# A change to a kernel

A Trainium2 kernel in raw Bass. Each change is traced through the code before it is run; then its result is given, and at the end why.

## The inputs

From the reference program:

~~~python
kernel_name = 'mk_adaln_attn_ffn_d1_seqx_r8_3db5d1'
~~~

The reference program's inputs, by name, type and shape:

~~~text
x: float32 [128, 32, 512]
itok_B_0_15: int32 [128]
itok_B_78_3631: int32 [128]
L0_cond_weights: float32 [16, 32, 32]
L0_attn_Wq: float32 [4096, 512]
L0_attn_Wkr: float32 [512, 512]
L0_attn_Wdk: float32 [512, 512]
L0_attn_Wupk: float32 [512, 512]
L0_attn_Wupv: float32 [1024, 512]
L0_attn_Wo: float32 [512, 4096]
L0_cond2_log_dt: float32 [32]
L0_cond2_C: float32 [32, 64, 2]
L0_cond2_log_A_real: float32 [32, 64]
L0_cond2_A_imag: float32 [32, 64]
L0_cond2_D: float32 [32]
L0_ffn_W: float32 [512, 512]
L0_ffn_b: float32 [512]
L0_ffn_A: float32 [512, 32]
L0_ffn_Bmat: float32 [32, 512]
L0_ffn_LiMEs: float32 [8, 32]
~~~

## The kernel

This version passes the check below. Parts that the changes do not touch are left out, as marked.

~~~python
from contextlib import ExitStack
import math
import numpy as np
import concourse.bass as bass
from concourse import mybir
F32 = mybir.dt.float32
F32R = mybir.dt.float32r
I32 = mybir.dt.int32
ALU = mybir.AluOpType
ACT = mybir.ActivationFunctionType
AX = mybir.AxisListType
P = 128
BATCH, SEQ, DM = 128, 32, 512
TOK = BATCH * SEQ
KB = DM // P
KVH, GRP, HD = 8, 4, 128
CH = 512
BCH = CH // SEQ
QTOK = 1024
NQ = TOK // QTOK
# ... lines 21 to 23 left out
NE, RANK = 8, 32
NC_, NF_ = 16, 32
# ... lines 26 to 40 left out
C_ID = C_MASK + SEQ
# ... lines 42 to 66 left out
    return c
NCH = TOK // CH
HQ = GRP * CH
class Shared:
    pass
def shared(nc, ctx):
    def sb(name, shape, dt=F32):
        return ctx.enter_context(nc.sbuf_tensor(name, shape, dt))
# ... lines 75 to 82 stand in the diff
    sh.xt = flat[:, 0:2 * HQ].rearrange("p (t f) -> p t f", f=DM)
    sh.stage = flat[:, 2 * HQ:3 * HQ].rearrange("p (b j n) -> p b j n", b=2, j=2)
    sh.qT = flat[:, 3 * HQ:4 * HQ].rearrange("p (g t) -> p g t", g=GRP)
    sh.swapped = flat[:, 4 * HQ:4 * HQ + 5 * CH].rearrange("p (i t) -> p i t", i=5)
    sh.kT, sh.vT, sh.sc = (flat[:, 4 * HQ + i * CH:4 * HQ + (i + 1) * CH] for i in (5, 6, 7))
    sh.zrow = flat[0:SEQ, 4 * HQ + 5 * CH:4 * HQ + 5 * CH + P]
    sh.kern = flat[0:NC_, 4 * HQ + 6 * CH:4 * HQ + 8 * CH].rearrange("p (h c) -> p h c", c=NF_)
    sh.acc = sh.x2[:, NCH - 2:, :, :]
    sh.cst_in, sh.len_in = sem("cst_in"), sem("len_in")
    sh.x_in, sh.bdc_in = sem("x_in"), sem("bdc_in")
    sh.stage_in = [sem("stage_in0"), sem("stage_in1")]
    sh.w_lo_done = sem("w_lo_done")
# ... lines 95 to 100 stand in the diff
    for i in range(2):
        sp.dma_start(sh.xt[:, 4 * i:4 * i + 4, :],
                     io["x_tok"][bass.ds(q * QTOK + i * 512, 512), :].rearrange("(t p) f -> p t f", p=P))\
          .then_inc(sh.x_in, 16)
def load_cond(sp, scratch, sh, q):
    for b in range(4):
        sp.dma_start(sh.bdc[32 * b:32 * b + 32, :, 32 * b:32 * b + 32],
                     scratch["wg"].rearrange("(t b) (c d) -> b c t d", b=4, c=SEQ)
                     [b, :, bass.ds(q * (QTOK // P), QTOK // P), :]).then_inc(sh.bdc_in, 16)
def load_queries(sp, io, sh, kind, place, head):
    src = io["wqT"].rearrange("(k p) (m n) -> p k m n", p=P, n=GRP * HD)[
        :, 2 * kind:2 * kind + 2, bass.ds(head, 1), :]
    sp.dma_start(sh.stage[:, place % 2, :, :].unsqueeze(2), src).then_inc(sh.stage_in[place % 2], 16)
def load_toeplitz(sp, scratch, sh, dst, s, i):
    base = scratch["kpad"][bass.ds(s, 1), 0:DM]
    src = bass.AP(tensor=base.tensor, offset=base.offset, ap=[[1, P], [1, DM]])
    sp.dma_start(dst, src).then_inc(sh.toep_in[i], 16)
def weights_and_ssm(nc, io, scratch, sh):
    with ExitStack() as ctx:
        def sb(name, shape, dt=F32):
            return ctx.enter_context(nc.sbuf_tensor(name, shape, dt))
        def sem(name):
            return ctx.enter_context(nc.semaphore(name))
        cst = sh.cst
        wdk = sb("a_wdk", [P, KB, DM])
        wupk = sb("a_wupk", [P, KB, DM])
# ... lines 127 to 152 left out
        pg = ctx.enter_context(nc.psum_tensor("a_pg", [P, 2, 512], F32))
        cst_in, ssm_in, cond_in = sh.cst_in, sem("a_ssm_in"), sem("a_cond_in")
# ... lines 155 to 174 left out
        def _(sp):
            sp.dma_start(cst[:], io["consts"]).then_inc(cst_in, 16)
            sp.dma_start(condi[:], io["cond"].partition_broadcast(NST)).then_inc(cond_in, 16)
# ... lines 178 to 183 left out
            for n, name in ((0, "log_A_real"), (2, "A_imag"), (3, "C_re"), (4, "C_im")):
                for half in range(2):
                    sp.dma_start(par[half * NSTATE:(half + 1) * NSTATE, n, :], io[name]).then_inc(ssm_in, 16)
            sp.dma_start(par[:, 1, :], io["log_dt"].partition_broadcast(P)).then_inc(ssm_in, 16)
            sp.dma_start(dskip[:], io["D"].rearrange("(a h) -> a h", a=1)).then_inc(ssm_in, 16)
            load_keys(1)
            sp.dma_start(wupv[:], io["wupvT"].rearrange("(c p) n -> p c n", p=P)).then_inc(wupv_in, 16)
            sp.dma_start(wcond[:], io["w_cond"]).then_inc(wcond_in, 16)
            sp.dma_start(wkr[:], io["wkrT"].rearrange("(c p) n -> p c n", p=P)).then_inc(wkr_in, 16)
            sp.wait_ge(wg_ready, 2)
            sp.dma_start(scratch["wg"], wg[:]).then_inc(wg_out, 16)
            load_tokens(sp, io, sh, 0)
            for kind in range(2):
                sp.wait_ge(sh.w_lo_done, 2 * kind + 1)
# ... lines 198 to 200 left out
            sp.dma_start(sh.lens_i[:], io["length"].partition_broadcast(P)).then_inc(sh.len_in, 16)
            for m in range(KB):
                sp.wait_ge(unfolded, KB + 2 * (m + 1))
                sp.wait_ge(roped, m + 1)
                sp.dma_start(scratch["wkv"][m], wkv[:, m, :, :]).then_inc(wkv_out, 16)
            sp.wait_ge(zeroed, 1)
            sp.dma_start(scratch["kpad"][:, 0:P - 1], zrow[:, 0:P - 1]).then_inc(sh.kpad_out, 16)
# ... lines 208 to 212 left out
        def _(pool):
            pool.memset(sh.stage[:, 0, 0, 0:1], 0.0).then_inc(sh.w_lo_done, 1)
            pool.memset(sh.bdc[:], 0.0).then_inc(sh.w_lo_done, 1)
            pool.memset(sh.stage[:, 1, 0, 0:1], 0.0).then_inc(sh.w_lo_done, 1)
# ... lines 217 to 222 left out
        def _(act):
# ... lines 224 to 227 left out
            for m in range(KB):
                act.wait_ge(folded, m + 1)
                act.activation(wkv[:, m, :, 0:HD].rearrange("p h (a r) -> p h a r", a=2)[:, :, :, 32:64],
                               pe[m][:].rearrange("p (h a r) -> p h a r", h=KVH, a=2), ACT.Copy).then_inc(unfolded, 1)
            for j in range(2):
                act.wait_ge(gathered, j + 1)
                act.activation(wg[:, j * 512:(j + 1) * 512], pg[:, j, :], ACT.Copy).then_inc(wg_ready, 1)
            for i in range(2 * KB):
# ... lines 236 to 239 left out
                act.activation(wkv[:, i // 2, 4 * (i % 2):4 * (i % 2) + 4, HD:2 * HD],
                               pe[(KB + i) % 6][:].rearrange("p (h d) -> p h d", h=4), ACT.Copy).then_inc(unfolded, 1)
        @block.tensor
        def _(t):
# ... lines 244 to 249 left out
            def fold(bank, m, w, blocks):
                for c in blocks:
                    mm = t.matmul(bank, wdk[:, c, m * P:(m + 1) * P], w[:, c, :], start=c == 0, stop=c == KB - 1)
                return mm
            for half in range(2):
                t.wait_ge(keys_in[half], 32)
                for m in range(KB):
                    mm = fold(pe[m][:], m, wupk, range(2 * half, 2 * half + 2))
                    if half:
                        mm.then_inc(folded, 1)
# ... lines 260 to 268 left out
            for h in range(SEQ):
                mm = t.matmul(pg[0:NC_, h // 16, (h % 16) * NF_:(h % 16 + 1) * NF_], lft[:, h, :], rgt[:, h, :],
                              start=True, stop=True)
            mm.then_inc(kernel_mm, 1)
        @block.vector
        def _(v):
            done = [0]
            def then(ins):
                done[0] += 1
                ins.then_inc(chain, 1)
                v.wait_ge(chain, done[0])
            def mul(out, a, b):
                then(v.tensor_tensor(out, a, b, ALU.mult))
            def add(out, a, b, op=ALU.add):
                then(v.tensor_tensor(out, a, b, op))
            v.wait_ge(cond_in, 16)
            v.wait_ge(cst_in, 16)
# ... lines 286 to 305 left out
            v.tensor_tensor(y, par[:, 2, :], dt, ALU.mult).then_inc(xy_ready, 1)
            v.wait_ge(xy_ready, 1)
            v.tensor_tensor(mag[:], x.unsqueeze(2).to_broadcast([P, SEQ, NC_ + NF_]),
                            cst[:, C_LAG + NC_:C_LAG + NC_ + NC_ + NF_].unsqueeze(1).to_broadcast([P, SEQ, NC_ + NF_]),
                            ALU.mult).then_inc(mag_ready, 1)
# ... lines 311 to 368 left out
            v.tensor_tensor(lft[:], lft[:], mag[:, :, 0:NC_], ALU.mult).then_inc(factors, 1)
            v.tensor_tensor(rgt[:], sn[:, :, 2 * NC_:2 * NC_ + NF_], mag[:, :, NC_:NC_ + NF_],
                            ALU.mult).then_inc(factors, 1)
# ... lines 372 to 376 left out
            v.tensor_tensor(kern[0:1, :, 0], kern[0:1, :, 0], dskip[:], ALU.add).then_inc(kern_ready, 1)
def attention(nc, io, scratch, sh):
    with ExitStack() as ctx:
        def sb(name, shape, dt=F32):
            return ctx.enter_context(nc.sbuf_tensor(name, shape, dt))
        def sem(name):
            return ctx.enter_context(nc.semaphore(name))
        cst, bdc, xt, stage, qT, swapped, kT, vT, acc = (
            sh.cst, sh.bdc, sh.xt, sh.stage, sh.qT, sh.swapped, sh.kT, sh.vT, sh.acc)
        sc = sh.sc.rearrange("p (a k) -> p a k", k=SEQ)
        h_hi, h_lo = sb("h_hi", [P, KB, QTOK], F32R), sb("h_lo", [P, KB, QTOK], F32R)
        wq_hi, wq_lo = (sb(f"wq_{x}", [P, 2, KB, GRP * HD], F32R) for x in ("hi", "lo"))
        wkv_hi, wkv_lo = (sb(f"wkv_{x}", [P, 2, KB, 2 * HD], F32R) for x in ("hi", "lo"))
        wo_hi, wo_lo = (sb(f"wo_{x}", [P, GRP, DM], F32R) for x in ("hi", "lo"))
        v_hi, v_lo = (sb(f"v_{x}", [P, TPC, HD], F32R) for x in ("hi", "lo"))
        pr = sb("b_pr", [P, GRP * TPC, SEQ])
        red = sb("b_red", [P, 2, GRP * TPC])
        rcp = sb("b_rcp", [P, GRP * TPC])
        diag_hi, diag_lo = (sb(f"diag_{x}", [P, TPC, 4, GRP * SEQ], F32R) for x in ("hi", "lo"))
        o_hi, o_lo = sb("o_hi", [P, GRP, CH], F32R), sb("o_lo", [P, GRP, CH], F32R)
        proj = [ctx.enter_context(nc.psum_tensor(f"proj{i}", [P, 512], F32)) for i in range(3)]
        ps = ctx.enter_context(nc.psum_tensor("scores", [P, 512], F32))
        ob = [ctx.enter_context(nc.psum_tensor(f"outs{i}", [P, 512], F32)) for i in range(4)]
        first_banks = proj + ob + [ps]
# ... lines 401 to 407 stand in the diff
        proj_done = sem("proj_done")
        swap_done = sem("swap_done")
        cos_done = sem("cos_done")
        sin_done = sem("sin_done")
        rope_done = sem("rope_done")
        vT_done = sem("vT_done")
        v_mm = sem("v_mm")
        v_hi_done, v_lo_done = sem("v_hi_done"), sem("v_lo_done")
# ... lines 416 to 438 left out
        def pieces(w, kinds, last=False):
# ... lines 440 to 450 left out
        def early(u, last):
# ... lines 452 to 472 left out
        def _(sp):
# ... lines 474 to 477 left out
            def store_sums(q, c):
                sp.wait_ge(acc_done, q * (4 * UPQ) + 4 * (UPQ + c))
                sp.wait_ge(cst_in, 16)
                sp.dma_start(scratch["x2T"][bass.ds(q * 2 + c, 1)].rearrange("a p o t -> (a p) o t"),
                             acc[:, c, :, :]).then_inc(acc_out[c], 16)
            def load_piece(pair, place, kind, own, following):
                sp.wait_ge(w_lo_done, pair * 20 + (2 * place + 1))
                sp.wait_ge(cst_in, 16)
# ... lines 486 to 489 left out
                if kind == KV:
                    src = scratch["wkv"].rearrange("k p h n -> p k h n")[:, :, bass.ds(following, 1), :]
                    dst = dst.rearrange("p a (k n) -> p (a k) n", k=2).unsqueeze(2)
                else:
                    g = 2 * (kind - OA)
                    src = io["woT"].rearrange("(h g p) o -> p h g o", p=P, g=GRP)[:, bass.ds(own, 1), g:g + 2, :]
                    dst = dst.unsqueeze(1)
                sp.dma_start(dst, src).then_inc(stage_in[place % 2], 16)
# ... lines 498 to 512 left out
            def next_sums(q, c):
                sp.wait_ge(acc_out[c], q * 16 + 16)
                sp.wait_ge(cst_in, 16)
                load_sums(c, q * QTOK + (QTOK + c * CH))
            load_piece(0, *FIRST_PIECES[2][:2], 0, 0)
            for c in range(2):
                load_sums(c, c * CH)
            load_pair(0, 0, 2, False)
            with sp.Fori(0, NQ - 1) as q:
                with sp.Fori(1, 3) as p:
                    load_pair(q * 4 + p, p, p * 2 + 2, False)
                sp.wait_ge(h_mm, q * (QTOK // P) + QTOK // P)
                sp.wait_ge(cst_in, 16)
                load_tokens(sp, io, sh, q + 1)
                load_cond(sp, scratch, sh, q + 1)
                load_pair(q * 4 + 3, 3, 0, False)
                load_pair(q * 4 + 4, 0, 2, False, q)
            with sp.Fori(1, 3) as p:
                load_pair((NQ - 1) * 4 + p, p, p * 2 + 2, False)
            load_pair(NQ * 4 - 1, 3, 0, True)
            def load_x2(c):
                sp.dma_start(sh.x2[:, c, :, :], scratch["x2T"][c]).then_inc(sh.x2_in, 16)
            sp.wait_ge(h_mm, NQ * (QTOK // P))
            for c in range(2):
                sp.wait_ge(acc_out[c], (NQ - 1) * 16)
            for c in (0, 1):
                load_x2(c)
            for i in range(2):
                load_toeplitz(sp, scratch, sh, bdc[:, 4 * i:4 * i + 4, :].rearrange("p t c -> p (t c)"), i, i)
            sp.wait_ge(w_lo_done, 3 + 6 + 10 * NQ * KVH - 6)
            load_x2(2)
            sp.wait_ge(scores_done, NQ * UPQ)
            for c in (3, 4):
# ... lines 546 to 551 stand in the diff
            pool.memset(diag_lo[:].bitcast(F32), 0.0).then_inc(cleared, 1)
            pool.wait_ge(cst_in, 16)
            def split(pair, listed):
                for place, kind, w in listed:
                    for j in range(2):
                        pool.wait_ge(w_hi_done, pair * 20 + (2 * place + j + 1))
                        pool.tensor_tensor(half(kind, 1, w, j), stage[:, place % 2, j, :],
                                           half(kind, 0, w, j).bitcast(F32), ALU.subtract).then_inc(w_lo_done, 1)
            def rotate(i, n):
# ... lines 561 to 563 left out
                pool.tensor_tensor(s, s, table(i, 1), ALU.mult).then_inc(sin_done, 1)
                pool.wait_ge(sin_done, n * 5 + (r + 1))
                pool.wait_ge(cos_done, n * 5 + (r + 1))
                pool.tensor_tensor(target(i), target(i), swapped[:, r, :], ALU.add).then_inc(rope_done, 1)
            def step(u, n, pair, q, last):
                for i in (Q0, Q1, Q2):
                    rotate(i, n)
                split(pair, early(u, last))
                for i in (KEYS, Q3):
                    rotate(i, n)
                split(pair, late(u, last))
# ... lines 575 to 578 left out
        def _(act):
            act.wait_ge(cst_in, 16)
            def split(pair, listed, n):
                for place, kind, w in listed:
                    act.wait_ge(stage_in[place % 2], pair * 80 + 16 * (place // 2 + 1))
                    if kind == OA:
                        act.wait_ge(acc_done, n * 4)
                    for j in range(2):
                        act.activation(half(kind, 0, w, j), stage[:, place % 2, j, :], ACT.Copy)\
                           .then_inc(w_hi_done, 1)
            def swap(i, n):
# ... lines 590 to 592 left out
                act.activation(swapped[64:128, r, :], proj[i % 3][0:64, :], ACT.Copy).then_inc(swap_done, 1)
# ... lines 594 to 609 left out
            def h_hi_tile(t, q, banks=proj):
                act.wait_ge(h_mm, q * (QTOK // P) + (t + 1))
                act.activation(h_hi[:, :, t * P:(t + 1) * P], banks[t % len(banks)][:].rearrange("p (k t) -> p k t", k=KB),
                               ACT.Copy).then_inc(h_hi_done, 1)
            def step(u, n, pair, q, last):
# ... lines 615 to 624 left out
                act.activation(vT[:], proj[VALUES % 3][:], ACT.Copy).then_inc(vT_done, 1)
# ... lines 626 to 632 left out
                act.activation(v_hi[:], ps[:].rearrange("p (t d) -> p t d", t=TPC), ACT.Copy).then_inc(v_hi_done, 1)
# ... lines 634 to 647 left out
        def _(v):
            for i in range(KB):
                v.memset(red[:, 0, i:i + 1], 0.0).then_inc(acc_done, 1)
            v.wait_ge(cst_in, 16)
# ... lines 652 to 654 left out
            def softmax_front(n):
# ... lines 656 to 658 left out
                v.tensor_tensor(sc[:], sc[:], mask, ALU.add).then_inc(smax, 1)
# ... lines 660 to 662 left out
                v.tensor_tensor(sc[:], sc[:], per_row(red[:, 0, :]), ALU.subtract).then_inc(smax, 1)
            def softmax_back(n):
                v.wait_ge(exp_done, n)
                v.tensor_reduce(red[:, 1, :], pr[:], AX.X, ALU.add).then_inc(smax, 1)
# ... lines 667 to 669 left out
                v.tensor_tensor(pr[:], pr[:], per_row(rcp[:]), ALU.mult).then_inc(smax, 1)
# ... lines 671 to 673 left out
            def diag_parts(n):
                for b in range(4):
                    v.wait_ge(diag_hi_done, n * 4 + (b - 3))
                    block_ = diag_hi[32 * b:32 * b + 32, :, b, :].bitcast(F32)
                    v.tensor_tensor(diag_lo[32 * b:32 * b + 32, :, b, :],
                                    sc[32 * b:32 * b + 32, :, :].rearrange("p (t g) k -> p t (g k)", t=TPC), block_,
                                    ALU.subtract).then_inc(diag_lo_done, 1)
            def v_low(n):
                v.wait_ge(v_hi_done, n + 1)
                v.tensor_tensor(v_lo[:], ps[:].rearrange("p (t d) -> p t d", t=TPC), v_hi[:].bitcast(F32),
                                ALU.subtract).then_inc(v_lo_done, 1)
# ... lines 685 to 688 left out
            def out_lo(n):
                for t in range(TPC):
# ... lines 691 to 693 left out
                    v.tensor_tensor(view(o_lo), ob[t][:].rearrange("p (b g s) -> p b g s", b=4, g=GRP),
                                    view(o_hi).bitcast(F32), ALU.subtract).then_inc(o_lo_done, 1)
            def h_lo_tile(t, q, banks=proj):
                v.wait_ge(h_hi_done, q * (QTOK // P) + (t + 1))
                h = slice(t * P, (t + 1) * P)
                v.tensor_tensor(h_lo[:, :, h], banks[t % len(banks)][:].rearrange("p (k t) -> p k t", k=KB),
                                h_hi[:, :, h].bitcast(F32), ALU.subtract).then_inc(h_lo_done, 1)
            def accumulate(n, c, tiles=((),) * KB, q=None, unit=True):
                for o in range(KB):
                    v.wait_ge(wo_done, n * 4 + (o - 3))
                    a = acc[:, c, o, :]
                    v.tensor_tensor(a, a, ob[o][:], ALU.add).then_inc(acc_done, 1)
# ... lines 706 to 742 left out
        def _(t_):
            def product(out, left, right, blocks):
                for k in range(blocks):
                    (l_hi, l_lo), (r_hi, r_lo) = left(k), right(k)
                    t_.matmul(out, l_hi, r_hi, start=k == 0, stop=False)
                    t_.matmul(out, l_hi, r_lo, start=False, stop=False)
                    mm = t_.matmul(out, l_lo, r_hi, start=False, stop=k == blocks - 1)
                return mm
            def item(i, u, n):
# ... lines 752 to 763 left out
                cols = slice(m * HD, (m + 1) * HD)
                product(proj[i % 3][:], lambda k: (wh[:, w, k, cols], wl[:, w, k, cols]),
                        lambda k: (h_hi[:, k, tok], h_lo[:, k, tok]), KB).then_inc(proj_done, 1)
            def turn_values(n):
# ... lines 768 to 770 left out
                for t in range(TPC):
                    mm = t_.transpose(ps[:, t * HD:(t + 1) * HD], vT[:, t * P:(t + 1) * P], cst[:, C_ID:C_ID + P])
                mm.then_inc(v_mm, 1)
# ... lines 774 to 780 left out
            def output(n, o):
                cols = slice(o * P, (o + 1) * P)
# ... lines 783 to 785 left out
            def mix_tile(t, q, banks=proj):
                if t >= len(banks):
                    t_.wait_ge(h_lo_done, q * (QTOK // P) + (t - 2))
                for k in range(KB):
                    mm = t_.matmul(banks[t % len(banks)][:, k * P:(k + 1) * P], xt[:, t, k * P:(k + 1) * P], bdc[:, t, :],
                                   start=True, stop=True)
                mm.then_inc(h_mm, 1)
# ... lines 793 to 795 left out
            def scores(n):
                t_.wait_ge(rope_done, n * 5 + 5)
                t_.wait_ge(v_lo_done, n + 1)
                for b in range(BCH):
                    s = slice(b * SEQ, (b + 1) * SEQ)
                    r = 32 * (b % 4)
                    mm = t_.matmul(ps[r:r + 32, (b // 4) * P:(b // 4 + 1) * P].rearrange("p (g s) -> p g s", g=GRP),
                                   kT[:, s], qT[:, :, s], start=True, stop=True)
                mm.then_inc(scores_done, 1)
            def step(u, n, pair, q, last):
                if u % 2 == 0:
                    t_.wait_ge(w_lo_done, n * 5 + (9 if prev(n) else 7))
                for i in (Q0, Q1, Q2, KEYS, VALUES):
                    if i == KEYS and not prev(n):
                        t_.wait_ge(w_lo_done, 9)
# ... lines 811 to 814 left out
                if prev(n):
                    t_.wait_ge(o_lo_done, n * 4)
                    if u % 2:
                        t_.wait_ge(w_lo_done, n * 5 + (8 if last else 12))
# ... lines 819 to 832 left out
                if mixes(u, last):
# ... lines 834 to 845 left out
def ssm_and_ffn(nc, io, scratch, sh, out):
    ANCH = TOK // 2
    NT = ANCH // P
    EARLY = 2
    SPLIT = 3
    HU = 4
    with ExitStack() as ctx:
        def sb(name, shape, dt=F32):
            return ctx.enter_context(nc.sbuf_tensor(name, shape, dt))
# ... lines 855 to 872 stand in the diff
        bias8 = sb("c_bias8", [RANK + NE, 1])
        zh = sb("c_zh", [RANK + NE, TOK])
        gate = sb("c_gate", [P, NT, 2 * NE])
        g0, g1, g2 = (sb(f"c_g{i}", [P, NT, NE]) for i in range(3))
# ... lines 877 to 888 stand in the diff
        peak_local, peak_all = sem("peak_local"), sem("peak_all")
        g_exp_in, g_exp = sem("g_exp_in"), sem("g_exp")
        chain = sem("c_chain")
        w_ready, w_turned, w_copied = sem("w_ready"), sem("w_turned"), sem("w_copied")
        b_done, z_hi_done = sem("b_done"), sem("z_hi_done")
        z_dup_done, z_lo_done = sem("z_dup_done"), sem("z_lo_done")
# ... lines 895 to 944 stand in the diff
        @block.tensor
        def _(t_):
            t_.wait_ge(x2_in, (NCH - 2) * 16)
            t_.wait_ge(sh.acc_done, KB + NQ * UPQ * KB)
            with t_.Fori(0, SEQ // HU) as g:
                for i in range(HU):
# ... lines 951 to 974 stand in the diff
                mm = t_.matmul(bank[6][:, i * 2 * NE:(i + 1) * 2 * NE],
# ... lines 976 to 991 stand in the diff
            for i in range(4):
                if i >= 2:
                    t_.wait_ge(w_copied, i - 1)
                for j in range(4):
                    mm = t_.transpose(bank[6 + i % 2][0:NE, j * P:(j + 1) * P], g0[:, 4 * i + j, :], cst[:, C_ID:C_ID + P])
                mm.then_inc(w_turned, 1)
            for i in range(4):
# ... lines 999 to 1006 stand in the diff
            t_.wait_ge(z_dup_done, 4)
            t_.wait_ge(z_lo_done, 4)
            with t_.Fori(0, SPLIT) as c:
                base(c + SPLIT, True)
                for o in range(KB):
                    t_.wait_ge(fin_done, c * KB + (o + 1))
                    t_.matmul(bank[4 + o][:], b_split[:, o * P:(o + 1) * P], z_split[:, bass.ds(c * CH, CH)],
                              start=True, stop=True).then_inc(delta_mm, 1)
            with t_.Fori(2 * SPLIT, NCH) as c:
# ... lines 1016 to 1022 stand in the diff
                    cols = bass.ds(c * (2 * CH) + i * CH, CH)
                    act.activation(zh[0:RANK, cols], bank[4 + i][0:RANK, :], ACT.Copy).then_inc(zh_done, 1)
                    act.activation(zh[RANK:RANK + NE, cols], bank[4 + i][RANK:RANK + NE, :], ACT.Identity, bias=bias8[RANK:, :])\
                       .then_inc(zh_done, 1)
            act.wait_ge(g_exp_in, 1)
# ... lines 1028 to 1033 stand in the diff
                act.activation(z_split[0:RANK, cols], zh[0:RANK, cols], ACT.Copy).then_inc(z_hi_done, 1)
                act.activation(z_split[RANK:2 * RANK, cols], zh[0:RANK, cols], ACT.Copy).then_inc(z_dup_done, 1)
        @block.vector
        def _(v):
            done = [0]
            def then(ins):
                done[0] += 1
                ins.then_inc(chain, 1)
                v.wait_ge(chain, done[0])
# ... lines 1043 to 1050 stand in the diff
            for o in range(KB):
# ... lines 1052 to 1077 stand in the diff
            then(v.tensor_scalar(big[:, 3, :], big[:, 3, :], 0.5, None, ALU.mult))
            then(v.tensor_scalar(g0[:], gate[:, :, 0:NE], big[:, 3, 0:1], None, ALU.mult))
            then(v.tensor_scalar(g1[:], gate[:, :, NE:], big[:, 3, 1:2], None, ALU.mult))
            then(v.tensor_tensor(g0[:], g0[:], g1[:], ALU.add))
            then(v.tensor_reduce(row[:, 0, :], g0[:], AX.X, ALU.max))
            v.tensor_tensor(g0[:], g0[:], per_token(row[:, 0, :]), ALU.subtract).then_inc(g_exp_in, 1)
            v.wait_ge(g_exp, 1)
            then(v.tensor_reduce(row[:, 0, :], g1[:], AX.X, ALU.add))
            then(v.reciprocal(row[:, 1, :], row[:, 0, :]))
            then(v.tensor_tensor(g0[:], g1[:], per_token(row[:, 1, :]), ALU.mult))
            for i in range(NT):
                ins = v.max(top[:, i, :], g0[:, i, :])
            then(ins)
            v.tensor_tensor(g1[:], g0[:], top[:, :, 1:2].to_broadcast([P, NT, NE]), ALU.subtract).then_inc(g_exp_in, 1)
            v.wait_ge(g_exp, 2)
            then(v.tensor_scalar(g2[:], g2[:], 1.0, None, ALU.add))
            then(v.reciprocal(g2[:], g2[:]))
            then(v.tensor_tensor(g0[:], g0[:], g2[:], ALU.mult))
            then(v.tensor_reduce(row[:, 0, :], g0[:], AX.X, ALU.add))
# ... lines 1097 to 1107 stand in the diff
                v.scalar_tensor_tensor(z, z, 0.5, bank[4 + i % 2][0:RANK, :].unsqueeze(2).to_broadcast([RANK, 512, 2]),
                                       ALU.mult, ALU.mult).then_inc(mix_done, 1)
            for i in range(4):
                cols = slice(i * 1024, (i + 1) * 1024)
# ... lines 1112 to 1145 stand in the diff
        weights_and_ssm(nc, io, scratch, sh)
        attention(nc, io, scratch, sh)
        ssm_and_ffn(nc, io, scratch, sh, out)
def layouts(x, itok_B_0_15, itok_B_78_3631, L0_cond_weights, L0_attn_Wq, L0_attn_Wkr, L0_attn_Wdk, L0_attn_Wupk,
            L0_attn_Wupv, L0_attn_Wo, L0_cond2_log_dt, L0_cond2_C, L0_cond2_log_A_real, L0_cond2_A_imag, L0_cond2_D,
            L0_ffn_W, L0_ffn_b, L0_ffn_A, L0_ffn_Bmat, L0_ffn_LiMEs):
    def rev(a, axis):
        a = np.moveaxis(a, axis, 0)
        a = a.reshape(KB, P, *a.shape[1:])[:, ::-1].reshape(a.shape)
        return np.moveaxis(a, 0, axis)
    tok = x.reshape(TOK, DM)
    return {
# ... lines 1158 to 1164 left out
        "wT": rev(L0_ffn_W.T, 1), "wza": np.concatenate([L0_ffn_A, L0_ffn_W[:NE].T], 1),
        "bias": rev(L0_ffn_b, 0).reshape(KB, P).T, "bias8": L0_ffn_b[:NE], "bmat": rev(L0_ffn_Bmat, 1),
        "limes": L0_ffn_LiMEs, "limesT": L0_ffn_LiMEs.T,
    }
def kernel(**inputs):
# ... lines 1170 to 1172 left out
    arrays, io = {}, {}
    for name, a in layouts(**{k: np.asarray(v) for k, v in inputs.items()}).items():
        a = np.ascontiguousarray(a)
        arrays[f"in_{name}"] = a
        io[name] = nc.dram_tensor(f"in_{name}", a.shape, mybir.dt.from_np(a.dtype), kind="ExternalInput").ap()
# ... lines 1178 to 1182 left out
~~~

## The check

Each version is built for the chip and then run in the instruction-level simulator with its race detector on. The run must end, and the outputs must be finite and agree with the reference within bounds. A version can fail by a data race, a semaphore race, a deadlock, NaN or inf, wrong values, a read of memory that it has not written, or a refusal by the build. The simulator fills memory that was never written with NaN and refuses most reads of bytes that still belong to an earlier tile.

## Change 1, to the kernel above

~~~diff
--- before.py
+++ after.py
@@ -75,8 +75,9 @@
     def sem(name):
         return ctx.enter_context(nc.semaphore(name))
     sh = Shared()
+    sh.x2_offset = nc.sbuf_base
+    sh.x2 = sb("x2", [P, NCH, KB, CH])
     sh.cst = sb("cst", [P, C_W])
-    sh.x2 = sb("x2", [P, NCH, KB, CH])
     sh.bdc = sb("bdc", [P, QTOK // P, P])
     sh.lens_i = sb("lens_i", [P, BATCH], I32)
     flat = sh.x2[:].rearrange("p c o t -> p (c o t)")
@@ -95,6 +96,7 @@
     sh.acc_done = sem("acc_done")
     sh.kpad_out = sem("kpad_out")
     sh.x2_in = sem("x2_in")
+    sh.x2_out = [sem("x2_out0"), sem("x2_out1")]
     sh.toep_in = [sem(f"toep_in{i}") for i in range(4)]
     return sh
 def load_tokens(sp, io, sh, q):
@@ -401,7 +403,7 @@
         cst_in, x_in, bdc_in, stage_in, w_lo_done, acc_done = (
             sh.cst_in, sh.x_in, sh.bdc_in, sh.stage_in, sh.w_lo_done, sh.acc_done)
         acc_in = [sem("acc_in0"), sem("acc_in1")]
-        acc_out = [sem("acc_out0"), sem("acc_out1")]
+        acc_out = sh.x2_out
         w_hi_done = sem("w_hi_done")
         cleared = sem("b_cleared")
         h_mm, h_hi_done, h_lo_done = sem("h_mm"), sem("h_hi_done"), sem("h_lo_done")
@@ -546,6 +548,8 @@
                 load_x2(c)
             sp.wait_ge(diag_lo_done, NQ * UPQ * 4)
             load_x2(5)
+            for c in range(2):
+                store_sums(NQ - 1, c)
         @block.gpsimd
         def _(pool):
             pool.memset(diag_hi[:].bitcast(F32), 0.0).then_inc(cleared, 1)
@@ -855,18 +859,21 @@
         def sem(name):
             return ctx.enter_context(nc.semaphore(name))
         cst, x2, lens_i = sh.cst, sh.x2, sh.lens_i
-        yT = sb("c_y", [P, KB, TOK])
-        toep_ = sb("c_toep", [P, 2, DM])
+        y_hi = sb("c_y_hi", [P, NCH, KB, CH], F32R)
+        y_lo = nc.alloc_sbuf_tensor_at("c_y_lo", [P, NCH, KB, CH], F32R, offset=sh.x2_offset)
+        xs = sb("c_xs", [P, 3, KB, CH])
         toep = [sh.bdc[:, 4 * i:4 * i + 4, :].rearrange("p t c -> p (t c)") for i in range(2)]
-        toep += [toep_[:, i, :] for i in range(2)]
+        toep += [xs[:, 0, i, :] for i in range(2)]
+        y_tmp = [xs[:, 0, 2 + i, :].rearrange("p (o b) -> p o b", b=P) for i in range(2)]
+        wT = xs[:, 1, :, :]
+        w_hi, w_lo = (sb(f"c_w_{x}", [P, KB, DM], F32R) for x in ("hi", "lo"))
+        wza_hi, wza_lo = (sb(f"c_wza_{x}", [P, KB, P], F32R) for x in ("hi", "lo"))
         lens = sb("c_lens", [P, BATCH])
         keep = sb("c_keep", [P, KB, BATCH])
-        wT = sb("c_wT", [P, KB, DM])
         wza = sb("c_wza", [P, KB, RANK + NE])
-        bmat = sb("c_bmat", [3 * RANK, DM])
+        bmat = sb("c_bmat", [RANK, DM])
         b_split = sb("c_b_split", [3 * RANK, DM], F32R)
-        b_hi = sb("c_b_hi", [2 * RANK, DM], F32R)
-        z_split = sb("c_z_split", [3 * RANK, TOK], F32R)
+        z_split = y_hi[0:3 * RANK, 0:2, :, :].rearrange("p c o t -> p (c o t)")
         limes = sb("c_limes", [NE, RANK])
         pick = sb("c_pick", [RANK + NE, 2 * NE])
         bias = sb("c_bias", [P, KB])
@@ -877,12 +884,16 @@
         top = sb("c_top", [P, NT, 8])
         row = sb("c_row", [P, 2, NT])
         big = sb("c_big", [P, 4, 2])
-        wgt = sb("c_wgt", [NE, ANCH])
-        fin = sb("c_fin", [P, 4, CH])
+        wgt = [sh.bdc[0:NE, 0:4, :].rearrange("p t c -> p (t c)"), sh.bdc[0:NE, 4:8, :].rearrange("p t c -> p (t c)"),
+               keep[0:NE, :, :].rearrange("p o b -> p (o b)"), bmat[0:NE, :]]
         bank = [ctx.enter_context(nc.psum_tensor(f"c_ps{i}", [P, 512], F32)) for i in range(8)]
         cst_in, x2_in, par_in, len_in, toep_in = sh.cst_in, sh.x2_in, sem("c_par_in"), sh.len_in, sh.toep_in
+        wT_in, wza_in = sem("wT_in"), sem("wza_in")
+        wza_clear, wza_hi_done, wza_lo_done = sem("wza_clear"), sem("wza_hi_done"), sem("wza_lo_done")
+        w_hi_done, w_lo_done = sem("c_w_hi_done"), sem("c_w_lo_done")
+        y_hi_done, y_lo_done = sem("y_hi_done"), sem("y_lo_done")
+        xs_in = [sem(f"xs_in{i}") for i in range(3)]
         conv_done, y_done = sem("conv_done"), sem("y_done")
-        keep_done = sem("keep_done")
         zh_mm, zh_done = sem("zh_mm"), sem("zh_done")
         pick_clear, pick_in = sem("pick_clear"), sem("pick_in")
         gate_mm, gate_done = sem("gate_mm"), sem("gate_done")
@@ -895,50 +906,81 @@
         mix_mm, mix_done = sem("mix_mm"), sem("mix_done")
         base_mm, base_done = sem("base_mm"), sem("base_done")
         delta_mm, fin_done = sem("delta_mm"), sem("fin_done")
-        out_done = [sem(f"out_done{i}") for i in range(4)]
+        out_done = [sem(f"out_done{i}") for i in range(3)]
         block = ctx.enter_context(nc.Block())
-        def at_position(ap, s):
-            return ap.rearrange("p o (b s) -> p o b s", s=SEQ)[:, :, :, bass.ds(s, 1)]
-        def x2_at_position(blocks, s):
-            return x2[:, :, 0:blocks, :].rearrange("p c o (b s) -> p o c b s", s=SEQ)[:, :, :, :, bass.ds(s, 1)]\
+        def at_position(ap, blocks, s):
+            return ap[:, :, 0:blocks, :].rearrange("p c o (b s) -> p o c b s", s=SEQ)[:, :, :, :, bass.ds(s, 1)]\
                 .rearrange("p o c b s -> p o c (b s)")
-        def x2_chunk(c, o):
-            return x2[:, bass.ds(c, 1), o, :].rearrange("p a t -> p (a t)")
+        def by_chunk(ap):
+            return ap.rearrange("p o (c b) -> p o c b", c=NCH)
+        def chunk(ap, c, o):
+            return ap[:, bass.ds(c, 1), o, :].rearrange("p a t -> p (a t)")
+        def place(c):
+            return 0 if c == 0 else 1 + (c - 1) % 2
+        def partial(c, o):
+            return xs[:, 0, o, :] if c == 0 else x2[:, c - 1, o, :]
         @block.sync
         def _(sp):
             for i in range(2, HU):
                 load_toeplitz(sp, scratch, sh, toep[i], i, i)
-            with sp.Fori(0, SEQ // HU - 1) as g:
-                for i in range(HU):
-                    sp.wait_ge(conv_done, g * HU + (i + 1))
-                    sp.wait_ge(cst_in, 16)
-                    load_toeplitz(sp, scratch, sh, toep[i], g * HU + (HU + i), i)
-            sp.dma_start(wT[:], io["wT"].rearrange("(k p) n -> p k n", p=P)).then_inc(par_in, 16)
-            sp.dma_start(wza[:], io["wza"].rearrange("(k p) n -> p k n", p=P)).then_inc(par_in, 16)
-            for i in range(3):
-                sp.dma_start(bmat[i * RANK:(i + 1) * RANK, :], io["bmat"]).then_inc(par_in, 16)
+            sp.dma_start(wza[:], io["wza"].rearrange("(k p) n -> p k n", p=P)).then_inc(wza_in, 16)
+            sp.dma_start(wT, io["wT"].rearrange("(k p) n -> p k n", p=P)).then_inc(wT_in, 16)
+            sp.dma_start(bmat[:], io["bmat"]).then_inc(par_in, 16)
             sp.dma_start(limes[:], io["limes"]).then_inc(par_in, 16)
             sp.dma_start(bias[:], io["bias"]).then_inc(par_in, 16)
             sp.dma_start(bias8[RANK:, :], io["bias8"].rearrange("(p a) -> p a", a=1)).then_inc(par_in, 16)
             sp.wait_ge(pick_clear, 1)
             sp.dma_start(pick[0:RANK, 0:NE], io["limesT"]).then_inc(pick_in, 16)
             sp.dma_start(pick[RANK:, NE:], io["consts"][0:NE, C_ID:C_ID + NE]).then_inc(pick_in, 16)
-            def store(c, finished):
+            with sp.Fori(0, SEQ // HU - 1) as g:
+                for i in range(HU):
+                    sp.wait_ge(conv_done, g * HU + (i + 1))
+                    sp.wait_ge(cst_in, 16)
+                    load_toeplitz(sp, scratch, sh, toep[i], g * HU + (HU + i), i)
+            def load_x2(c):
+                sp.dma_start(xs[:, place(c), :, :], scratch["x2T"][c]).then_inc(xs_in[place(c)], 16)
+            for i in range(2):
+                sp.wait_ge(sh.x2_out[i], NQ * 16)
+            load_x2(2)
+            sp.wait_ge(y_lo_done, 2 + SEQ)
+            load_x2(0)
+            sp.wait_ge(w_lo_done, KB)
+            load_x2(1)
+            def store(c):
+                early = c < SPLIT
                 for o in range(KB):
-                    sp.wait_ge(finished, c * KB + (KB + o + 1))
-                    sp.wait_ge(cst_in, 16)
-                    sp.dma_start(out[o * P:(o + 1) * P, bass.ds(c * CH, CH)], fin[:, o, :])\
-                      .then_inc(out_done[o], 16)
-            with sp.Fori(0, SPLIT) as c:
-                store(c + SPLIT, base_done)
-                store(c, fin_done)
-            with sp.Fori(2 * SPLIT, NCH) as c:
-                store(c, base_done)
-            for o in range(KB):
-                sp.wait_ge(out_done[o], NCH * 16)
+                    sp.wait_ge(fin_done if early else base_done, c * KB + (KB + o + 1))
+                    src = partial(c, o) if early else xs[:, place(c), o, :]
+                    sp.dma_start(out[o * P:(o + 1) * P, c * CH:(c + 1) * CH], src)\
+                      .then_inc(out_done[0 if early else place(c)], 16)
+            for c in (SPLIT, SPLIT + 1):
+                sp.wait_ge(base_done, KB + KB * (c - 1))
+                load_x2(c)
+            for c in range(SPLIT, NCH):
+                store(c)
+                if c - SPLIT < SPLIT:
+                    store(c - SPLIT)
+                if c + 2 < NCH:
+                    sp.wait_ge(out_done[place(c)], 16 * KB * ((c - SPLIT) // 2 + 1))
+                    load_x2(c + 2)
+            sp.wait_ge(out_done[0], 16 * KB * SPLIT)
+            sp.wait_ge(out_done[1], 16 * KB * 3)
+            sp.wait_ge(out_done[2], 16 * KB * 2)
         @block.gpsimd
         def _(pool):
+            pool.memset(wza_hi[:].bitcast(F32), 0.0).then_inc(wza_clear, 1)
+            pool.memset(wza_lo[:].bitcast(F32), 0.0).then_inc(wza_clear, 1)
             pool.memset(pick[:], 0.0).then_inc(pick_clear, 1)
+            for i in range(2):
+                pool.memset(y_tmp[i][:, 0, 0:1], 0.0).then_inc(y_lo_done, 1)
+            for i in range(2):
+                pool.wait_ge(sh.x2_out[i], NQ * 16)
+            with pool.Fori(0, SEQ // HU) as g:
+                for i in range(HU):
+                    pool.wait_ge(y_hi_done, g * HU + (i + 1))
+                    pool.tensor_tensor(at_position(y_lo, KB, g * HU + i), by_chunk(y_tmp[i % 2]),
+                                       at_position(y_hi, KB, g * HU + i).bitcast(F32), ALU.subtract)\
+                        .then_inc(y_lo_done, 1)
             pool.wait_ge(peak_local, 1)
             pool.partition_all_reduce(big[:, 1, :], big[:, 0, :], P, bass.bass_isa.ReduceOp.max)\
                 .then_inc(peak_all, 1)
@@ -951,24 +993,39 @@
                     t_.wait_ge(toep_in[i], g * 16 + 16)
                     t_.wait_ge(y_done, g * HU + (i + 1))
                     for d in range(KB):
-                        mm = t_.matmul(bank[i][:, d * P:].rearrange("p (o c b) -> p o c b", c=NCH, b=BCH),
+                        mm = t_.matmul(by_chunk(bank[i][:, d * P:].rearrange("p (o b) -> p o b", b=P)),
                                        toep[i][:, d * P:(d + 1) * P],
-                                       x2_at_position(KB - d, g * HU + i),
+                                       at_position(x2, KB - d, g * HU + i),
                                        start=d == 0, stop=d == KB - 1)
                     mm.then_inc(conv_done, 1)
-            t_.wait_ge(y_done, HU + SEQ)
-            t_.wait_ge(par_in, 8 * 16)
+            def product(out_, left, c, last=True):
+                for k in range(KB):
+                    l_hi, l_lo = left(k)
+                    r_hi, r_lo = chunk(y_hi, c, k), chunk(y_lo, c, k)
+                    t_.matmul(out_, l_hi, r_hi, start=k == 0, stop=False)
+                    t_.matmul(out_, l_hi, r_lo, start=False, stop=False)
+                    mm = t_.matmul(out_, l_lo, r_hi, start=False, stop=last and k == KB - 1)
+                return mm
+            t_.wait_ge(y_lo_done, 2 + SEQ)
+            t_.wait_ge(wza_lo_done, 1)
             def low_rank(c, first):
                 for i in range(2):
                     if not first:
                         t_.wait_ge(zh_done, c * 4 + (2 * i - 2))
-                    for k in range(KB):
-                        mm = t_.matmul(bank[4 + i][0:RANK + NE, :], wza[:, k, :], yT[:, k, bass.ds(c * (2 * CH) + i * CH, CH)],
-                                       start=k == 0, stop=k == KB - 1)
-                    mm.then_inc(zh_mm, 1)
+                    product(bank[4 + i][:], lambda k: (wza_hi[:, k, :], wza_lo[:, k, :]), c * 2 + i)\
+                        .then_inc(zh_mm, 1)
             low_rank(0, True)
             with t_.Fori(1, NCH // 2) as c:
                 low_rank(c, False)
+            def base(c, whole):
+                for o in range(KB):
+                    cols = slice(o * P, (o + 1) * P)
+                    t_.wait_ge(base_done, c * KB + (o + 1))
+                    mm = product(bank[o][:], lambda k: (w_hi[:, k, cols], w_lo[:, k, cols]), c, not whole)
+                    if whole:
+                        mm = t_.matmul(bank[o][:], b_split[:, cols], z_split[:, bass.ds(c * CH, CH)],
+                                       start=False, stop=True)
+                    mm.then_inc(base_mm, 1)
             t_.wait_ge(zh_done, 2 * NCH)
             t_.wait_ge(pick_in, 32)
             for i in range(NT):
@@ -976,16 +1033,7 @@
                                zh[0:RANK + NE, 2 * P * i:2 * P * (i + 1)].rearrange("p (a s) -> p a s", s=2)[:, :, 1],
                                pick[:], start=True, stop=True)
             mm.then_inc(gate_mm, 1)
-            def base(c, whole):
-                for o in range(KB):
-                    t_.wait_ge(base_done, c * KB + (o + 1))
-                    for k in range(KB):
-                        mm = t_.matmul(bank[o][:], wT[:, k, o * P:(o + 1) * P], yT[:, k, bass.ds(c * CH, CH)],
-                                       start=k == 0, stop=k == KB - 1 and not whole)
-                    if whole:
-                        mm = t_.matmul(bank[o][:], b_split[:, o * P:(o + 1) * P], z_split[:, bass.ds(c * CH, CH)],
-                                       start=False, stop=True)
-                    mm.then_inc(base_mm, 1)
+            t_.wait_ge(w_lo_done, KB)
             with t_.Fori(0, EARLY) as c:
                 base(c, False)
             t_.wait_ge(w_ready, 1)
@@ -999,8 +1047,7 @@
                 t_.wait_ge(w_copied, i + 1)
                 if i >= 2:
                     t_.wait_ge(mix_done, i - 1)
-                t_.matmul(bank[4 + i % 2][0:RANK, :], limes[:], wgt[:, i * 512:(i + 1) * 512],
-                          start=True, stop=True).then_inc(mix_mm, 1)
+                t_.matmul(bank[4 + i % 2][0:RANK, :], limes[:], wgt[i], start=True, stop=True).then_inc(mix_mm, 1)
             with t_.Fori(EARLY, SPLIT) as c:
                 base(c, False)
             t_.wait_ge(b_done, 1)
@@ -1016,7 +1063,18 @@
                 base(c, True)
         @block.scalar
         def _(act):
-            act.wait_ge(par_in, 8 * 16)
+            act.wait_ge(wza_in, 16)
+            act.wait_ge(wza_clear, 2)
+            act.activation(wza_hi[:, :, 0:RANK + NE], wza[:], ACT.Copy).then_inc(wza_hi_done, 1)
+            with act.Fori(0, SEQ // HU) as g:
+                for i in range(HU):
+                    act.wait_ge(y_done, g * HU + (HU + i + 1))
+                    act.activation(at_position(y_hi, KB, g * HU + i), by_chunk(y_tmp[i % 2]), ACT.Copy)\
+                       .then_inc(y_hi_done, 1)
+            act.wait_ge(wT_in, 16)
+            act.wait_ge(par_in, 4 * 16)
+            for k in range(KB):
+                act.activation(w_hi[:, k, :], wT[:, k, :], ACT.Copy).then_inc(w_hi_done, 1)
             with act.Fori(0, NCH // 2) as c:
                 for i in range(2):
                     act.wait_ge(zh_mm, c * 2 + (i + 1))
@@ -1028,6 +1086,7 @@
             act.activation(g1[:], g0[:], ACT.Exp).then_inc(g_exp, 1)
             act.wait_ge(g_exp_in, 2)
             act.activation(g2[:], g1[:], ACT.Exp, scale=-2.0).then_inc(g_exp, 1)
+            act.wait_ge(base_mm, 2 * KB)
             for i in range(4):
                 cols = slice(i * 1024, (i + 1) * 1024)
                 act.wait_ge(mix_done, i + 1)
@@ -1043,8 +1102,8 @@
             def per_token(ap):
                 return ap.unsqueeze(2).to_broadcast([P, NT, NE])
             for o in range(KB):
-                v.memset(fin[:, o, 0:1], 0.0).then_inc(base_done, 1)
-                v.memset(fin[:, o, 1:2], 0.0).then_inc(fin_done, 1)
+                v.memset(big[:, o, 0:1], 0.0).then_inc(base_done, 1)
+                v.memset(big[:, o, 1:2], 0.0).then_inc(fin_done, 1)
             v.wait_ge(len_in, 16)
             v.wait_ge(cst_in, 16)
             then(v.tensor_copy(lens[:], lens_i[:]))
@@ -1052,26 +1111,27 @@
                 v.tensor_scalar(keep[:, o, :], lens[:], cst[:, C_PIDX + o:C_PIDX + o + 1], None, ALU.is_gt)\
                  .then_inc(y_done, 1)
             v.wait_ge(y_done, HU)
+            v.wait_ge(wza_hi_done, 1)
+            v.tensor_tensor(wza_lo[:, :, 0:RANK + NE], wza[:], wza_hi[:, :, 0:RANK + NE].bitcast(F32), ALU.subtract)\
+             .then_inc(wza_lo_done, 1)
             with v.Fori(0, SEQ // HU) as g:
                 for i in range(HU):
                     v.wait_ge(conv_done, g * HU + (i + 1))
-                    v.tensor_tensor(at_position(yT[:], g * HU + i), bank[i][:].rearrange("p (o b) -> p o b", b=P).unsqueeze(3),
-                                    keep[:].unsqueeze(3), ALU.mult).then_inc(y_done, 1)
+                    v.wait_ge(y_lo_done, g * HU + (i + 1))
+                    v.tensor_tensor(y_tmp[i % 2], bank[i][:].rearrange("p (o b) -> p o b", b=P), keep[:], ALU.mult)\
+                     .then_inc(y_done, 1)
+            for k in range(KB):
+                v.wait_ge(w_hi_done, k + 1)
+                v.tensor_tensor(w_lo[:, k, :], wT[:, k, :], w_hi[:, k, :].bitcast(F32), ALU.subtract).then_inc(w_lo_done, 1)
+            v.wait_ge(par_in, 4 * 16)
+            for i in (0, 2):
+                then(v.tensor_copy(b_split[i * RANK:(i + 1) * RANK, :], bmat[:]))
+            v.tensor_tensor(b_split[RANK:2 * RANK, :], bmat[:], b_split[0:RANK, :].bitcast(F32), ALU.subtract)\
+             .then_inc(b_done, 1)
             v.wait_ge(gate_mm, 1)
             then(v.tensor_copy(gate[:].rearrange("p t e -> p (t e)"), bank[6][:, 0:NT * 2 * NE]))
             v.tensor_reduce(big[:, 0, :], gate[:].rearrange("p t (s e) -> p s t e", s=2), AX.XY, ALU.max,
                             apply_absolute_value=True).then_inc(peak_local, 1)
-            def base(c):
-                for o in range(KB):
-                    v.wait_ge(base_mm, c * KB + (o + 1))
-                    xs = x2_chunk(c, o)
-                    v.scalar_tensor_tensor(xs, bank[o][:], bias[:, o:o + 1], xs, ALU.add, ALU.add)\
-                     .then_inc(base_done, 1)
-            for i in (0, 2):
-                then(v.tensor_copy(b_split[i * RANK:(i + 1) * RANK, :], bmat[i * RANK:(i + 1) * RANK, :]))
-            then(v.tensor_copy(b_hi[RANK:2 * RANK, :], bmat[RANK:2 * RANK, :]))
-            v.tensor_tensor(b_split[RANK:2 * RANK, :], bmat[RANK:2 * RANK, :], b_hi[RANK:2 * RANK, :].bitcast(F32),
-                            ALU.subtract).then_inc(b_done, 1)
             v.wait_ge(peak_all, 1)
             then(v.tensor_scalar(big[:, 2, :], big[:, 1, :], 1e-6, None, ALU.max))
             then(v.reciprocal(big[:, 3, :], big[:, 2, :]))
@@ -1097,11 +1157,28 @@
             then(v.tensor_scalar(row[:, 0, :], row[:, 0, :], 1e-9, None, ALU.add))
             then(v.reciprocal(row[:, 1, :], row[:, 0, :]))
             v.tensor_tensor(g0[:], g0[:], per_token(row[:, 1, :]), ALU.mult).then_inc(w_ready, 1)
-            with v.Fori(0, EARLY) as c:
+            def base(c):
+                v.wait_ge(xs_in[place(c)], 16)
+                for o in range(KB):
+                    v.wait_ge(base_mm, c * KB + (o + 1))
+                    v.scalar_tensor_tensor(partial(c, o), bank[o][:], bias[:, o:o + 1], xs[:, place(c), o, :],
+                                           ALU.add, ALU.add).then_inc(base_done, 1)
+            def whole(c):
+                v.wait_ge(xs_in[place(c)], 16 * ((c - 1) // 2 + 1))
+                for o in range(KB):
+                    v.wait_ge(base_mm, c * KB + (o + 1))
+                    x = xs[:, place(c), o, :]
+                    v.scalar_tensor_tensor(x, bank[o][:], bias[:, o:o + 1], x, ALU.add, ALU.add).then_inc(base_done, 1)
+            def last_sum(c):
+                for o in range(KB):
+                    v.wait_ge(delta_mm, c * KB + (o + 1))
+                    x = partial(c, o)
+                    v.tensor_tensor(x, bank[4 + o][:], x, ALU.add).then_inc(fin_done, 1)
+            for c in range(EARLY):
                 base(c)
             for i in range(4):
                 v.wait_ge(w_turned, i + 1)
-                v.tensor_copy(wgt[:, i * 512:(i + 1) * 512], bank[6 + i % 2][0:NE, :]).then_inc(w_copied, 1)
+                v.tensor_copy(wgt[i], bank[6 + i % 2][0:NE, :]).then_inc(w_copied, 1)
             for i in range(4):
                 v.wait_ge(mix_mm, i + 1)
                 z = zh[0:RANK, i * 1024:(i + 1) * 1024].rearrange("p (a s) -> p a s", s=2)
@@ -1112,34 +1189,18 @@
                 v.wait_ge(z_hi_done, i + 1)
                 v.tensor_tensor(z_split[2 * RANK:, cols], zh[0:RANK, cols], z_split[0:RANK, cols].bitcast(F32),
                                 ALU.subtract).then_inc(z_lo_done, 1)
-            with v.Fori(EARLY, SPLIT) as c:
+            for c in range(EARLY, SPLIT):
                 base(c)
-            def whole(c, used):
-                for o in range(KB):
-                    v.wait_ge(base_mm, c * KB + (o + 1))
-                    if used is not None:
-                        v.wait_ge(out_done[o], used * 16)
-                    v.scalar_tensor_tensor(fin[:, o, :], bank[o][:], bias[:, o:o + 1], x2_chunk(c, o),
-                                           ALU.add, ALU.add).then_inc(base_done, 1)
-            def last_sum(c, used):
-                for o in range(KB):
-                    v.wait_ge(delta_mm, c * KB + (o + 1))
-                    v.wait_ge(out_done[o], used * 16)
-                    v.tensor_tensor(fin[:, o, :], bank[4 + o][:], x2_chunk(c, o), ALU.add)\
-                     .then_inc(fin_done, 1)
-            whole(SPLIT, None)
-            last_sum(0, 1)
-            with v.Fori(1, SPLIT) as c:
-                whole(c + SPLIT, c * 2)
-                last_sum(c, c * 2 + 1)
-            with v.Fori(2 * SPLIT, NCH) as c:
-                whole(c, c)
+            for c in range(SPLIT, NCH):
+                whole(c)
+                if c - SPLIT < SPLIT:
+                    last_sum(c - SPLIT)
 def program(nc, io, out):
     scratch = {
         "wg": nc.dram_tensor("wg_scratch", [BATCH, SEQ * SEQ], F32, kind="Internal").ap(),
         "wkv": nc.dram_tensor("wkv_scratch", [KB, P, KVH, 2 * HD], F32, kind="Internal").ap(),
         "kpad": nc.dram_tensor("kpad_scratch", [SEQ, KPAD], F32, kind="Internal").ap(),
-        "x2T": nc.dram_tensor("x2T_scratch", [NCH - 2, P, KB, CH], F32, kind="Internal").ap(),
+        "x2T": nc.dram_tensor("x2T_scratch", [NCH, P, KB, CH], F32, kind="Internal").ap(),
     }
     with ExitStack() as ctx:
         sh = shared(nc, ctx)
~~~

### Trace

1. Hunks in order.
 - `shared`: `x2` moves ahead of `cst`, and `sh.x2_offset` records `nc.sbuf_base`. `x2_out` is added and becomes attention's `acc_out`.
 - Attention sync: `store_sums(NQ - 1, c)` for both c.
 - FFN buffers: `y_hi`, `y_lo` over `x2`, and `xs` (which also holds `toep[2:4]`, `y_tmp`, `wT`). Weights are split in hi/lo parts, `z_split` lies in `y_hi`, `wgt` in `bdc`/`keep`/`bmat`, and `fin` is gone.
 - Sync: new load and store schedule. Pool: memsets and the `y_lo` loop. Tensor: three-term products, moved waits. Scalar: `wza_hi`, `y_hi`, `w_hi`, a wait on `base_mm`. Vector: `y_tmp`, `w_lo`, moved `b_split`, unrolled tail.
 - `x2T` grows from 6 to 8 chunks.

2. Space, bytes per partition.
 - Added: `xs` 24576, `w_hi/w_lo` 16384, `wza_hi/wza_lo` 4096, together 45056.
 - Removed: `toep_` 4096, `wT` 8192, `b_hi` 2048, `z_split` 16384, `wgt` 8192, `fin` 8192, together 47104.
 - `yT` and `y_hi` are both 65536, `bmat` keeps 2048, and `y_lo` is placed over `x2`. The FFN phase shrinks by 2048 bytes, so space closes.

3. Does the new store read finished sums and stay in bounds?
 - For q=NQ-1, c=0 the wait is 4·UPQ·NQ. With the 4 memsets, that is all units but the last. c=1 waits for 4 more, the full count that the FFN tensor block also uses.
 - Destinations are chunks 6 and 7 of 8.
 - The earlier wait `(NQ - 1) * 16` on `acc_out` precedes these stores on the same issuer, so their increments cannot meet it. The final value is NQ·16, which sync and pool wait for. The semaphore now lives in the outer context.

4. `y_lo` overlays `x2`. Can it destroy convolution input?
 - Convolution n reads position n only: `at_position(x2, KB - d, g * HU + i)`.
 - Pool writes position n after `y_hi_done` n+1. That follows ACT's wait `y_done` n+5, and vector's wait `conv_done` n+1.
 - Chunks 6 and 7 are also being read by the final stores, and pool waits `x2_out` NQ·16 on both first.
 - Position n+1, read meanwhile by TensorE, is a different set of words, 4 bytes beside the written ones in a stride of 32 elements. The overlap is interleaved, not shared.

5. `y_tmp` has two places.
 - n=0 waits `y_lo_done` 1 and n=1 waits 2: the pool memsets.
 - n=2 waits 3, memsets plus `y_lo` 0, which frees place 0. n=17 waits 18, giving `y_lo` 15. n=31 waits 32, giving `y_lo` 29. HU is even, so `i % 2` equals n%2.
 - ACT's read of n-2 is finished too, since `y_lo` follows `y_hi`.
 - Bank i: TensorE at n waits `y_done` n+1 = 4+(n-4)+1, the drain of n-4.

6. Shapes and legality.
 - `at_position` gives [P, 4, 8, 16], and `by_chunk(y_tmp)` gives [P, 4, 8, 16].
 - Pool's operands are all SBUF, and vector drains PSUM first, so the rule in the Trainium skill's PSUM page that GpSimd cannot touch PSUM holds.
 - Each pattern has the partition dim and three free dims. Partitions come from dim 0.
 - Two-input vector operations start both SBUF inputs at partition 0, the new `bmat`/`b_split[0:RANK]` pair included.

7. Reuse of `xs`.
 - `toep[2:4]` uses rows 0,1 of place 0 and `y_tmp` uses rows 2,3. `load_x2(0)` waits `y_lo_done` 34, after every convolution and every `y_tmp` read.
 - `load_x2(1)` overwrites `wT` after `w_lo_done` 4, which follows `w_hi_done`. Chunk 2 goes to an untouched place.

8. Removed `par_in` wait on tensor: who guards `limes`?
 - ACT waits 4·16 before `w_hi`. The four DMAs are `bmat`, `limes`, `bias`, `bias8`. Vector's `w_lo` follows `w_hi`, and tensor waits `w_lo_done` 4. That closes it.
 - `wza_hi` and `wza_lo` are cleared before `wza_clear` 2. ACT waits for that, vector for ACT, and tensor for `wza_lo_done`. Columns 40..127 are zero, so bank rows above 39 are finite.

9. `z_split` over `y_hi` chunks 0 and 1: 2·4·512 = 4096 columns, as needed.
 - ACT waits `base_mm` 8, so `base(0)` and `base(1)` and all low-rank products before them are complete. The skill's TensorE page has matmuls complete in program order.
 - `base(2)` reads chunk 2. Vector's third part waits `z_hi_done`.

10. `partial(1)` and `partial(2)` write `x2` chunks 0 and 1 over `y_lo` chunks 0 and 1. They follow `base_mm` of chunks 1 and 2, behind products 0 and 1. Later matmuls read `y_lo` chunks 3 to 7 only.

11. `wgt` aliases.
 - `bdc` was last read by convolutions whose `conv_done` vector has met.
 - `keep` and `bmat` were last read by vector, whose later `then` waits on `chain` cover those reads. For `keep` the chain `y_done`, `y_hi_done`, `w_hi_done` also returns to vector.
 - `w_copied` covers each matmul read.

12. Tail counts.
 - Loads of 3 and 4 wait `base_done` 12 and 16: 4+4·2 and 4+4·3, the reads of chunks 1 and 2.
 - `whole` waits 32, 32, 48, 48, 64 for c=3..7. Place 1 receives chunks 1,3,5,7 (64) and place 2 receives 2,4,6 (48).
 - Reloads of 5, 6, 7 wait `out_done` 64, 64, 128 on places 1, 2, 1, the full totals issued by then. Final totals are 192, 192, 128, all waited for.

13. Could the tail deadlock?
 - `whole(5)` needs load 5, issued after `store(3)` and `store(0)`. Vector has passed `whole(3)` and `last_sum(0)`.
 - `whole(6)` needs `last_sum(1)` and `whole(7)` needs `last_sum(2)`, both earlier in vector's list.
 - TensorE's delta for c=1 waits `fin_done` 5 to 8, given by `last_sum(0)`.
 - Earlier, TensorE issues the gate matmuls before `base(0)`, and ACT issues both exponentials before its `base_mm` wait. No cycle appears.

14. Values: the product keeps hi·hi, hi·lo and lo·hi, as attention does, with one start per bank and stop moved to the `b_split` term when `whole` is true. The missing lo·lo term is tiny.

15. No fault was found. The riskiest access is the pool write of `y_lo` into live `x2`, closed by `v.wait_ge(conv_done, g * HU + (i + 1))` and pool's `x2_out` waits. What remains is whether `alloc_sbuf_tensor_at` lands exactly on `x2`, for which the Trainium skill does not say anything, and the interleaved strided accesses. The forecast is a pass.

Verdict before the run: it passes the check (chance of passing: 73 in 100).

### Result

The version was refused by the build.

~~~text
AssertionError: SBUF tensor c_y_lo_7454 offset=16481 not aligned to 32
  line 1240, in kernel: program(nc, io, out)
  line 1209, in program: ssm_and_ffn(nc, io, scratch, sh, out)
  line 863, in ssm_and_ffn: y_lo = nc.alloc_sbuf_tensor_at("c_y_lo", [P, NCH, KB, CH], F32R, offset=sh.x2_offset)
~~~

## Why change 1 failed

Another version passed the same check. Against the failing version:

~~~diff
--- before.py
+++ after.py
@@ -75,7 +75,7 @@
     def sem(name):
         return ctx.enter_context(nc.semaphore(name))
     sh = Shared()
-    sh.x2_offset = nc.sbuf_base
+    sh.x2_offset = (nc.sbuf_base + 31) // 32 * 32
     sh.x2 = sb("x2", [P, NCH, KB, CH])
     sh.cst = sb("cst", [P, C_W])
     sh.bdc = sb("bdc", [P, QTOK // P, P])
~~~

The build refuses `y_lo`. The change records `sh.x2_offset = nc.sbuf_base` before it allocates `x2`, then places `c_y_lo` there with `nc.alloc_sbuf_tensor_at(..., offset=sh.x2_offset)`. The message gives the rule and the number: an offset must be aligned to 32, and this one is 16481. Since 32 · 515 = 16480, the base stands one byte past a multiple of 32. So `nc.sbuf_base` is the raw end of what was allocated before, not the place where the next tensor starts.

The passing version differs by one line, `sh.x2_offset = (nc.sbuf_base + 31) // 32 * 32`, which gives 32 · 516 = 16512. If ordinary allocation rounds up in the same way, which is likely but not printed, `x2` itself starts at 16512. The recorded 16481 would then have been 31 bytes below the buffer that `y_lo` is meant to overlay. The repair would thus correct the address as well as satisfy the assertion; that the two tensors coincide is supported by the other version's pass, not shown by the message. The alignment rule comes from the message. The Trainium skill's SBUF page requires a start at a multiple of the element size, 4 bytes for fp32, and 16481 misses that too.

On a chip. The build refuses this version, so no program exists and nothing reaches a chip.

The trace in hindsight. Step 2 wrote "`y_lo` is placed over `x2`" as a fact and used it only to close the space sum. Step 15 came back to it, asking "whether `alloc_sbuf_tensor_at` lands exactly on `x2`", and still forecast a pass without testing the offset. Nothing in the trace asked what value `nc.sbuf_base` has or whether it is aligned. The printed code shows a raw allocator field read before `sb("x2", ...)` and passed on with no rounding, while every other SBUF buffer gets its address from the allocator or by slicing one that did. Step 15 also wrote that the skill says nothing here; its SBUF page has the heading "Operand start alignment", which bears on any hand-picked address. The exact 16481 is not printed before the run, but the missing rounding is. Step 7 says `load_x2(1)` overwrites `wT`; so does `load_x2(3)` later, harmlessly. Step 10 says that later matmuls read `y_lo` chunks 3 to 7 only. That is too narrow: while `partial(1)` is being written the products of chunk 2 are still to come and some of chunk 1 may be, and while `partial(2)` is being written those of chunk 2 may be. The step's conclusion stands, since none of them reads the chunk being overwritten (0 for `partial(1)`, 1 for `partial(2)`). The other version, with the same waits and aliases, passed.

To carry over. When a change records an allocator's current base and later places a tensor at that address by hand, check that the value is rounded to the allocator's alignment and equals the start of the buffer it should overlay.
